# A change to a kernel

A Trainium2 kernel in raw Bass. Each change is traced through the code before it is run; then its result is given, and at the end why.

## The inputs

From the reference program:

~~~python
kernel_name = 'mk_flamingo_gated_d4_seqx_r8_579d6e'
~~~

The reference program's inputs, by name, type and shape:

~~~text
x: float32 [4, 256, 128]
ctx_1024: float32 [4, 64, 128]
mask_Bx1x1xS2_ff0: float32 [4, 1, 1, 64]
mask_SxS_bc0: bool [256, 256]
g_xattn: float32 [4]
g_ffn: float32 [4]
L0_xattn_query_kernel: float32 [16, 128, 64]
L0_xattn_key_kernel: float32 [16, 128, 64]
L0_xattn_value_kernel: float32 [16, 128, 64]
L0_xattn_projection_kernel: float32 [16, 64, 128]
L0_xattn_projection_bias: float32 [128]
L0_ffn_W1: float32 [512, 128]
L0_ffn_b1: float32 [512]
L0_ffn_W2: float32 [128, 512]
L0_ffn_b2: float32 [128]
L0_ffn_scale: float32 []
L1_xattn_WQ: float32 [128, 1024]
L1_xattn_bQ: float32 [1024]
L1_xattn_WK: float32 [128, 1024]
L1_xattn_bK: float32 [1024]
L1_xattn_WV: float32 [128, 1024]
L1_xattn_bV: float32 [1024]
L1_xattn_WO: float32 [1024, 128]
L1_xattn_bO: float32 [128]
L1_ffn_expert_tokens: float32 [8, 128]
L1_ffn_W1: float32 [8, 128, 512]
L1_ffn_b1: float32 [8, 512]
L1_ffn_W2: float32 [8, 512, 512]
L1_ffn_b2: float32 [8, 512]
L1_ffn_W3: float32 [8, 512, 128]
L1_ffn_b3: float32 [8, 128]
L2_xattn_Wq: float32 [128, 128]
L2_xattn_bq: float32 [128]
L2_xattn_Wk: float32 [128, 128]
L2_xattn_bk: float32 [128]
L2_xattn_Wv: float32 [128, 128]
L2_xattn_bv: float32 [128]
L2_ffn_gate_w: float32 [8, 128]
L2_ffn_gate_up_proj: float32 [8, 1024, 128]
L2_ffn_down_proj: float32 [8, 128, 512]
L3_xattn_Wq: float32 [128, 128]
L3_xattn_Wk: float32 [128, 128]
L3_xattn_Wv: float32 [128, 128]
L3_xattn_hist_W: float32 [128, 256]
L3_xattn_hist_b: float32 [256]
L3_xattn_hist_ln_g: float32 [256]
L3_xattn_hist_ln_b: float32 [256]
L3_xattn_ctx_W1: float32 [256, 64]
L3_xattn_ctx_b1: float32 [64]
L3_xattn_ctx_W2: float32 [64, 1]
L3_xattn_ctx_b2: float32 [1]
L3_xattn_kg_W1: float32 [256, 128]
L3_xattn_kg_b1: float32 [128]
L3_xattn_kg_ln_g: float32 [128]
L3_xattn_kg_ln_b: float32 [128]
L3_xattn_kg_W2: float32 [128, 144]
L3_xattn_kg_b2: float32 [144]
L3_xattn_proj_W: float32 [128, 128]
L3_xattn_proj_b: float32 [128]
L3_ffn_router_w: float32 [8, 128]
L3_ffn_gate_w: float32 [8, 128, 256]
L3_ffn_up_w: float32 [8, 128, 256]
L3_ffn_down_w: float32 [8, 256, 128]
~~~

## The kernel

This version passes the check below. Parts that the changes do not touch are left out, as marked.

~~~python
import numpy as np
import concourse.bass as bass
from concourse import mybir
from contextlib import ExitStack, nullcontext
F32 = mybir.dt.float32
BF16 = mybir.dt.bfloat16
I32 = mybir.dt.int32
U32 = mybir.dt.uint32
U8 = mybir.dt.uint8
ALU = mybir.AluOpType
ACT = mybir.ActivationFunctionType
AX = mybir.AxisListType.X
P = 128
B, S, D = 4, 256, 128
T = B * S
NT = T // P
C = 64
EPS = 1e-5
def idle_matmuls(pe, keep, bank, times):
    for _ in range(times):
        pe.matmul(bank[:, 0:P], keep.identity[:], keep.iota[:], start=True, stop=True)
class Tally:
    def __init__(self, sem):
        self.sem, self.n, self.top, self.mark = sem, 0, None, 0
    def add(self, instruction, by=1):
        instruction.then_inc(self.sem, by)
        self.n += by
        return instruction
# ... lines 29 to 35 left out
    def wait(self, engine):
        engine.wait_ge(self.sem, self.now())
# ... lines 38 to 70 left out
    def sb(self, name, shape, dtype=F32):
        return self.stack.enter_context(self.nc.sbuf_tensor(f"{self.name}_{name}", shape, dtype))
    def psum(self, name, shape, dtype=F32):
        return self.stack.enter_context(self.nc.psum_tensor(f"{self.name}_{name}", shape, dtype))
    def sem(self, name):
        self.sems.append(self.stack.enter_context(self.nc.semaphore(f"{self.name}_{name}")))
        return self.sems[-1]
# ... lines 78 to 81 left out
def row(ap):
    return ap.rearrange("(a n) -> a n", a=1)
def setup(nc, a, keep, heads0):
    with Scope(nc, "setup") as s:
# ... lines 86 to 88 left out
        with s.block() as block:
            @block.sync
            def _(sp):
# ... lines 92 to 96 left out
                sp.dma_start(gates_raw[:, 0:B], row(a["g_xattn"]).to_broadcast([P, B])).then_inc(gates_loaded, 16)
                sp.dma_start(gates_raw[:, B:2 * B], row(a["g_ffn"]).to_broadcast([P, B])).then_inc(gates_loaded, 16)
                sp.wait_ge(gates_loaded, 32)
            @block.gpsimd
# ... lines 101 to 107 stand in the diff
                pool.iota(keep.spare[:], pattern=[[P, TILES]], base=SPARE, channel_multiplier=1,
                          allow_small_or_imprecise_dtypes=True)
                pool.memset(keep.identity[:], 0.0).then_inc(zeroed, 1)
                pool.memset(keep.neg_half[:], -0.5).then_inc(keep.half_made, 1)
                pool.wait_ge(zeroed, 1)
                pool.affine_select(out=keep.identity[:], in_=keep.identity[:], compare_op=ALU.not_equal, fill=1.0,
                                   base=0, pattern=[[-1, P]], channel_multiplier=1).then_inc(identity_made, 1)
# ... lines 115 to 118 left out
class RowStats:
    def __init__(self, keep, s):
        self.keep = keep
        self.stats, self.moments = s.sb("stats", [P, NT, 6]), s.sb("moments", [P, NT, 2])
        self.var_eps, self.rstd = s.sb("var_eps", [P, NT]), s.sb("rstd", [P, NT])
        self.stats_made, self.moments_made = s.sem("stats_made"), s.sem("moments_made")
        self.var_ready, self.rstd_ready = s.sem("var_ready"), s.sem("rstd_ready")
    def vector(self, dve):
        dve.wait_ge(self.keep.x_loaded, 16)
        for t in range(NT):
            self.stats_of_tile(dve, t)
        self.join_stats(dve)
    def stats_of_tile(self, dve, t):
        dve.bn_stats(self.stats[:, t, :], self.keep.x[:, t, :]).then_inc(self.stats_made, 1)
    def join_stats(self, dve):
        for t in range(NT):
            dve.wait_ge(self.stats_made, t + 1)
            dve.bn_aggr(self.moments[:, t, :], self.stats[:, t, :]).then_inc(self.moments_made, 1)
        dve.wait_ge(self.moments_made, NT)
        dve.tensor_scalar(self.var_eps[:], self.moments[:, :, 1], EPS, None, ALU.add).then_inc(self.var_ready, 1)
    def gpsimd(self, pool):
        pool.wait_ge(self.keep.half_made, 1)
        pool.wait_ge(self.var_ready, 1)
        pool.tensor_tensor(self.rstd[:], self.var_eps[:], self.keep.neg_half[:, 0:NT], ALU.pow)\
            .then_inc(self.rstd_ready, 1)
class HeadWeights:
# ... lines 145 to 148 left out
        self.bias, self.lift = s.sb("bias", [P, 24]), s.sb("lift", [P, 8])
# ... lines 150 to 153 left out
    def load_half(self, sp, half):
        wq_t, wk, wv, wo = self.weights
        cols = slice(512 * half, 512 * half + 512)
        flat = [w[:].rearrange("r p d -> r (p d)") for w in (self.wq_t, self.wo)]
        sp.dma_start(self.wk[:, cols], wk[:, cols]).then_inc(self.loaded[half], 16)
        sp.dma_start(self.wv[:, cols], wv[:, cols]).then_inc(self.loaded[half], 16)
        sp.dma_start(flat[0][:, cols], wq_t[:, cols]).then_inc(self.loaded[half], 16)
        sp.dma_start(flat[1][:, cols], wo[:, cols]).then_inc(self.wo_loaded[half], 16)
    def load_bias(self, sp):
        if self.biases is not None:
            sp.dma_start(self.bias[:], self.biases).then_inc(self.bias_loaded, 16)
        sp.dma_start(self.out_bias_rows[:], row(self.out_bias).to_broadcast([P, D])).then_inc(self.out_bias_loaded, 16)
# ... lines 166 to 176 left out
def head_operands(nc, keep, name, w, scale, scores_rhs, values_rhs, norm, ps, warm, load_ahead=None, gates=None):
    pairs = 8
    with Scope(nc, name) as s:
        wq_t, wk, wv, wo, bias, biases = w.wq_t, w.wk, w.wv, w.wo, w.bias, w.biases is not None
# ... lines 181 to 184 left out
        sem = {n: s.sem(n) for n in names}
        norm.banks = ps[:, 0], ps[:, 1]
# ... lines 187 to 298 left out
        moments, rstd = rows.moments, rows.rstd
        xn = s.sb("xn", [P, NT, D])
# ... lines 301 to 313 left out
        sem = {n: s.sem(n) for n in names}
# ... lines 315 to 320 left out
                    pe.wait_ge(sem["xn_ready"], tiles[-1] + 1)
# ... lines 322 to 341 left out
                    pe.wait_ge(sem["exp_done"], (alone + 1) * (t + 1))
# ... lines 343 to 395 left out
                                       bias=lowest[:, t % 2, h:h + 1]).then_inc(sem["exp_done"], 1)
                    act.wait_ge(sem["centred"], t + 1)
                    act.activation(e[:, t % ring, alone:, :], e[:, t % ring, alone:, :], ACT.Exp)\
                        .then_inc(sem["exp_done"], 1)
# ... lines 400 to 419 left out
                                      ALU.subtract, ALU.mult).then_inc(sem["xn_ready"], 1)
# ... lines 421 to 431 left out
                        dve.wait_ge(sem["exp_done"], (alone + 1) * (t - 1))
# ... lines 433 to 462 left out
def wide_attention(nc, keep, name, scores_rhs, values_rhs, gate, norm, e, alone, next_heads=None):
    heads, pairs, ring = 16, 8, 3
    with Scope(nc, name) as s:
        xt = norm.xt
# ... lines 467 to 473 left out
        sem = {n: s.sem(n) for n in names}
        with s.block() as block:
# ... lines 476 to 537 left out
                    act.activation(e[:, t % ring, alone:, :], e[:, t % ring, alone:, :], ACT.Exp).then_inc(sem["exp_done"], 1)
# ... lines 539 to 551 left out
            def _(dve):
# ... lines 553 to 566 left out
                def invert(t):
                    if t >= NT:
                        return
                    dve.wait_ge(sem["exp_done"], t + 1)
# ... lines 571 to 576 left out
                    dve.reciprocal(inverse[:, t % 2, :], total[:, t % 2, :]).then_inc(sem["inverse_made"], 1)
# ... lines 578 to 597 left out
EXPERTS, CHOSEN = 8, 2
TILES = CHOSEN * NT + EXPERTS - 1
FIRST_ROW, SPARE = 1, 1 + CHOSEN * T
class Routes:
    def __init__(self, nc, s, name, before=0):
        self.gathers_before = [16 * before * len(range(u, TILES, 4)) for u in range(4)]
        self.scatters_after = [16 * (before + 1) * len(range(u, TILES, 4)) for u in range(4)]
        self.weight = s.sb(f"{name}_weight", [P, CHOSEN, NT])
        self.token_of, self.row_of = s.sb(f"{name}_token", [P, TILES], U32), s.sb(f"{name}_row", [P, TILES], U32)
# ... lines 607 to 695 stand in the diff
                    steps.wait(dve)
                dve.wait_ge(sem["logits_made"], 1)
                then(dve.tensor_copy(logits[:].rearrange("p t e -> p (t e)"), ps[:, 3, 0:NT * EXPERTS]))
                for t in range(NT):
                    steps.add(dve.max(best[:, t, :], logits[:, t, :]))
                steps.wait(dve)
                for t in range(NT):
# ... lines 703 to 709 stand in the diff
                                                best_f[:, k, :, None].to_broadcast([P, NT, EXPERTS]), ALU.is_equal))
# ... lines 711 to 766 stand in the diff
                steps.add(dve.tensor_scalar(routes.token_of[:], row_i[:], 1, None, ALU.logical_shift_right))
                then(dve.scalar_tensor_tensor(out=spare_row[:], in0=order, scalar=0.0, in1=keep.spare[:], op0=ALU.is_equal,
                                              op1=ALU.mult))
                steps.add(dve.tensor_tensor(routes.row_of[:], spare_row[:], order, ALU.add))
AHEAD = 4
def expert_index(engine, routes, j):
    return engine.value_load(routes.expert_of[0:1, bass.ds(j, 1)], min_val=0, max_val=EXPERTS - 1)
def move_tiles(pool, keep, sem, routes, slots, results, lag, beside=None):
# ... lines 775 to 777 left out
        pool.indirect_dma_start(routes.results, bass.IndirectOffsetOnAxis(ap=routes.row_of[:, j:j + 1], axis=0),
                                results[:, u, :], None).then_inc(keep.scattered[u], 16)
# ... lines 780 to 796 left out
def gelu_experts(nc, keep, name, routes, w, b1, b2, conv_weights, taps, load_ahead):
# ... lines 798 to 800 left out
    with Scope(nc, name) as s:
# ... lines 802 to 805 left out
        ps = s.psum("ps", [P, 6, 512])
# ... lines 807 to 811 left out
        sem = {n: s.sem(n) for n in names}
        with s.block() as block:
# ... lines 814 to 818 left out
            def _(pe):
                def turn_slots(j, u, round, first=False):
# ... lines 821 to 823 left out
                    pe.transpose(ps_x[:, 0:P], slots[:, u, :], keep.identity[:]).then_inc(sem["turned"], 1)
# ... lines 825 to 876 left out
            def _(act):
                def gelu(j, u, made, read, source, to, bias, done, first):
# ... lines 879 to 882 left out
                    for c in range(chunks):
                        act.activation(to[:, u, c, :], source[u][:, c * P:(c + 1) * P], ACT.Gelu,
                                       bias=bias[:, bass.ds(e * chunks + c, 1)]).then_inc(done, 1)
# ... lines 886 to 949 left out
        sem = {n: s.sem(n) for n in names}
# ... lines 951 to 1047 left out
    def __init__(self, keep, s, routes, out=None):
        self.keep, self.routes, self.out = keep, routes, out
# ... lines 1050 to 1055 left out
        rows = self.routes.results[FIRST_ROW:SPARE, :].rearrange("(t p k) d -> p t (k d)", k=CHOSEN, p=P)
# ... lines 1057 to 1060 left out
        x, routes = self.keep.x, self.routes
# ... lines 1062 to 1067 left out
    def add(self, block, rows=None):
        x = self.keep.x
        def stats(dve, t):
            dve.wait_ge(self.added, CHOSEN * (t + 1))
            rows.stats_of_tile(dve, t)
        @block.vector
        def _(dve):
            for t in range(NT):
                self.add_tile(dve, t)
                if rows and t:
                    stats(dve, t - 1)
            if rows:
                stats(dve, NT - 1)
                rows.join_stats(dve)
        if rows:
            block.gpsimd(rows.gpsimd)
        if self.out is not None:
            @block.sync
            def _(sp):
                self.load(sp)
                for b in range(B):
                    sp.wait_ge(self.added, 2 * CHOSEN * (b + 1))
                    sp.dma_start(self.out[b].rearrange("(u p) d -> p u d", p=P), x[:, 2 * b:2 * b + 2, :])\
                        .then_inc(self.stored, 16)
                sp.wait_ge(self.stored, 16 * B)
# ... lines 1093 to 1122 left out
        self.keep, self.w, self.taps = keep, w, taps
        self.eh, self.eh_t = s.sb("eh", [P, 2, wide]), s.sb("eh_t", [P, 2, 2, P])
        self.stats, self.moments, self.rstd = s.sb("eh_stats", [P, 2, 6]), s.sb("eh_moments", [P, 2, 2]), s.sb("eh_rstd", [P, 2, 1])
# ... lines 1126 to 1132 left out
        self.ones = s.sb("ones", [P, 2])
        self.ps = s.psum("ps_kernels", [P, 2, 512])
# ... lines 1135 to 1139 left out
        self.sem = {n: s.sem("k_" + n) for n in names}
        self.steps = Tally(self.sem["eh_steps"])
    def gpsimd(self, pool, n):
        sem, ones = self.sem, self.ones
        if n == 0:
            pool.memset(self.one[:], 1.0).then_inc(sem["ones_set"], 1)
            pool.memset(ones[:], 0.0).then_inc(sem["ones_set"], 1)
            pool.wait_ge(sem["ones_set"], 2)
            pool.memset(ones[0:C, 0:1], 1.0).then_inc(sem["ones_set"], 1)
            pool.memset(ones[C:P, 1:2], 1.0).then_inc(sem["ones_set"], 1)
        if n == 8:
            pool.wait_ge(sem["ones_set"], 4)
            pool.wait_ge(sem["var_ready"], 1)
            pool.tensor_tensor(self.rstd[:, :, 0], self.rstd[:, :, 0], self.keep.neg_half[:, 0:2], ALU.pow)\
                .then_inc(sem["rstd_ready"], 1)
        if n == 18:
            pool.wait_ge(sem["kp_var"], 1)
            pool.tensor_tensor(self.kp_rstd[:], self.kp_rstd[:], self.keep.neg_half[0:B, 0:1], ALU.pow)\
                .then_inc(sem["kp_rstd_ready"], 1)
    def tensor(self, pe, j):
        heads, wide, inner = 16, 2 * D, 64
        sem, w, ps, keep, eh = self.sem, self.w, self.ps, self.keep, self.eh
# ... lines 1162 to 1216 left out
    def scalar(self, act, j):
        inner, sem = 64, self.sem
        if j == 2:
            act.wait_ge(sem["gelu_in"], 1)
            act.activation(self.eh[:], self.eh[:], ACT.Gelu).then_inc(sem["eh_ready"], 1)
        if j == 4:
            act.wait_ge(sem["inner_made"], 1)
            act.wait_ge(self.w.ctx_loaded, 64)
            act.activation(self.inner_act[:], self.ps[0:inner, 0, 0:B * C], ACT.Gelu, bias=self.w.ctx_b1[:, 0:1])\
                .then_inc(sem["inner_ready"], 1)
        if j == 6:
            act.wait_ge(sem["aw_centred"], 1)
            act.activation(self.aw[:], self.aw[:], ACT.Exp).then_inc(sem["aw_exp"], 1)
        if j == 12:
            act.wait_ge(sem["kp_gelu_in"], 1)
            act.activation(self.kp[:], self.kp[:], ACT.Gelu).then_inc(sem["kp_ready"], 1)
        if j == 15:
            act.wait_ge(sem["k_centred"], 1)
            act.activation(self.softmaxed[:], self.softmaxed[:], ACT.Exp).then_inc(sem["k_exp"], 1)
    def vector(self, dve, j):
        heads, wide = 16, 2 * D
        sem, w, ps, eh, aw, kp, kernels, steps = self.sem, self.w, self.ps, self.eh, self.aw, self.kp, self.softmaxed, self.steps
        stats, moments, rstd = self.stats, self.moments, self.rstd
        def then(instruction):
            steps.add(instruction)
            steps.wait(dve)
# ... lines 1243 to 1254 left out
            dve.wait_ge(sem["rstd_ready"], 1)
# ... lines 1256 to 1322 left out
    scale = float(wide) ** -0.5
    with Scope(nc, name) as s:
        ps = s.psum("ps", [P, 8, 512])
        norm = Normed(s, keep, ps[:, 0], ps[:, 1], rows=rows)
# ... lines 1327 to 1343 left out
        sem = {n: s.sem(n) for n in names}
# ... lines 1345 to 1396 left out
                            pe.wait_ge(sem["spread"], b + 1)
# ... lines 1398 to 1414 left out
                            pe.wait_ge(sem["exp_done"], 2 * (n + 1))
# ... lines 1416 to 1444 left out
                                           accum_out=total[:, u:u + 1]).then_inc(sem["exp_done"], 1)
# ... lines 1446 to 1452 left out
                    def then(instruction):
                        steps.add(instruction)
                        steps.wait(dve)
# ... lines 1456 to 1468 left out
                            .then_inc(sem["spread"], 1)
# ... lines 1470 to 1521 left out
        ones, off = s.sb("ones", [P, 1]), s.sb("off", [P, 1])
        names = ["loaded", "ones_set", "causal_set", "causal_made", "steps", "off_ready", "off_counted", "flagged"]
        sem = {n: s.sem(n) for n in names}
# ... lines 1525 to 1542 left out
                steps = Tally(sem["steps"])
# ... lines 1544 to 1557 left out
        self.proj, self.bias = s.sb("proj", [P, D]), s.sb("bias", [P, D])
# ... lines 1559 to 1563 left out
def conv_attention_causal(nc, a, keep, name, w, taps, gate, rows):
    heads, wide, R, G, Q = 16, 8, 4, 4, 32
    minus_max, far = 3 * wide, 3 * wide + 1
    scale = float(wide) ** -0.5
# ... lines 1568 to 1572 left out
    with Scope(nc, name) as s:
        ps = s.psum("ps", [P, 8, 512])
        norm = Normed(s, keep, ps[:, 0], ps[:, 1], True, rows)
        xt = norm.xt
        wqv, wk, proj, bias = w.wqv, w.wk, w.proj, w.bias
# ... lines 1578 to 1605 left out
        sem = {n: s.sem(n) for n in names}
# ... lines 1607 to 1615 left out
        def read_of(what, half, which=0):
# ... lines 1617 to 1624 left out
        with s.block() as block:
# ... lines 1626 to 1795 left out
                            pe.wait_ge(sem["exp_done"], 2 * u + half)
# ... lines 1797 to 1812 left out
                        pe.wait_ge(sem["exp_done"], 2 * u + 2)
# ... lines 1814 to 1847 left out
            def _(act):
                with act.If(keep.mask_is_odd(act) < 1):
# ... lines 1850 to 1852 left out
                    for n, (what, at, which, reader) in enumerate(jobs):
# ... lines 1854 to 1862 left out
                        if what == "rows":
                            parts = bank(n).rearrange("p (x w h d) -> p x w h d", x=2, w=2, h=heads)
                            for x in range(2):
                                act.activation(q_rows[:, at, :, x * wide:(x + 1) * wide], parts[:, x, 0], ACT.Copy,
                                               scale=scale).then_inc(sem["rows_turned"], 1)
# ... lines 1868 to 1906 left out
                            .then_inc(sem["exp_done"], 1)
# ... lines 1908 to 1926 left out
            def _(dve):
                with dve.If(keep.mask_is_odd(dve) < 1):
# ... lines 1929 to 1945 left out
                    for n, (what, at, which, reader) in enumerate(jobs):
# ... lines 1947 to 1949 left out
                        if what == "keys":
# ... lines 1951 to 1956 left out
                            for b in range(2 * at, 2 * at + 2):
                                done = key_steps.add(dve.scalar_tensor_tensor(
# ... lines 1959 to 1987 left out
                    def maximum(u):
# ... lines 1989 to 2000 left out
                        if t:
                            top_steps.add(dve.tensor_tensor(top[:, u], top[:, u], top[:, u - 1], ALU.min))
                            top_steps.wait(dve)
# ... lines 2004 to 2010 left out
                    def mix(unit):
# ... lines 2012 to 2020 left out
                        dve.reciprocal(inverse[:, m], sums[:, m % 2, :, wide]).then_inc(sem["inverted"], 1)
# ... lines 2022 to 2042 left out
class Keep:
    def __init__(self, nc, s):
        self.x = s.sb("x", [P, NT, D])
        self.ctx_t = s.sb("ctx_t", [P, B * C])
        self.identity = s.sb("identity", [P, P])
# ... lines 2048 to 2056 stand in the diff
        self.gathered = [s.gpsimd_dma_sem(f"gathered{u}") for u in range(4)]
        self.scattered = [s.gpsimd_dma_sem(f"scattered{u}") for u in range(4)]
    def mask_is_odd(self, engine):
        return engine.value_load(self.odd_mask[0:1, 0:1], min_val=0, max_val=1)
class LatentWeights:
# ... lines 2062 to 2066 left out
    def load(self, a, sp):
# ... lines 2068 to 2074 left out
        sp.dma_start(self.out_bias[:], row(a["L2_xattn_bv"]).to_broadcast([P, D])).then_inc(self.loaded, 16)
def latent_operands(nc, keep, name, w, scores_rhs, values_rhs, scale, gate, load_results):
    heads = 16
    wide = D // heads
    with Scope(nc, name) as s:
# ... lines 2080 to 2083 left out
        ps = s.psum("ps", [P, 3, 512])
# ... lines 2085 to 2087 left out
        sem = {n: s.sem(n) for n in names}
        with s.block() as block:
            block.sync(load_results)
            @block.gpsimd
            def _(pool):
                pool.memset(head_mask[:], 1.0).then_inc(sem["ones_set"], 1)
                pool.wait_ge(sem["ones_set"], 1)
                pool.affine_select(out=head_mask[:], in_=head_mask[:], compare_op=ALU.is_ge, fill=0.0, base=0,
                                   pattern=[[-wide, heads]], channel_multiplier=1).then_inc(sem["lower_cut"], 1)
                pool.wait_ge(sem["lower_cut"], 1)
                pool.affine_select(out=head_mask[:], in_=head_mask[:], compare_op=ALU.is_ge, fill=0.0, base=wide - 1,
                                   pattern=[[wide, heads]], channel_multiplier=-1).then_inc(sem["mask_made"], 1)
# ... lines 2100 to 2108 left out
                pool.tensor_scalar(gated_bias[:], w.out_bias[:], gate, None, ALU.mult).then_inc(sem["bias_gated"], 1)
# ... lines 2110 to 2157 left out
class Normed:
    def __init__(self, s, keep, bank_a, bank_b, padded=False, rows=None, xn=None, lift=0.0):
        self.keep, self.banks, self.padded, self.lift = keep, (bank_a, bank_b), padded, lift
        self.xn, self.xt = s.sb("xn", [P, NT, D]) if xn is None else xn, s.sb("xt", [P, B, S + 2] if padded else [P, NT, P])
        self.rows, self.rows_given = rows or RowStats(keep, s), rows is not None
        self.xn_ready, self.xn_turned, self.xt_ready = s.sem("xn_ready"), s.sem("xn_turned"), s.sem("xt_ready")
    def vector(self, dve):
        rows = self.rows
        if not self.rows_given:
            rows.vector(dve)
        dve.wait_ge(rows.rstd_ready, 1)
        for t in range(NT):
            self.normalise(dve, t)
    def normalise(self, dve, t):
        dve.tensor_scalar(self.xn[:, t, :], self.keep.x[:, t, :], self.rows.moments[:, t, 0:1], self.rows.rstd[:, t:t + 1],
                          ALU.subtract, ALU.mult).then_inc(self.xn_ready, 1)
    def gpsimd(self, pool):
        if not self.rows_given:
            self.rows.gpsimd(pool)
    def tensor(self, pe):
        for t in range(NT):
            pe.wait_ge(self.xn_ready, t + 1)
            mm = pe.transpose(self.banks[t // 4][:, (t % 4) * P:(t % 4 + 1) * P], self.xn[:, t, :],
                              self.keep.identity[:])
            if t % 4 == 3:
                mm.then_inc(self.xn_turned, 1)
    def scalar(self, act):
        for n in range(2):
            act.wait_ge(self.xn_turned, n + 1)
            if self.padded:
                act.activation(self.xt[:, 2 * n:2 * n + 2, 1:S + 1], self.banks[n].rearrange("p (b k) -> p b k", b=2),
                               ACT.Copy).then_inc(self.xt_ready, 1)
            else:
                act.activation(self.xt[:, 4 * n:4 * n + 4, :].rearrange("p t k -> p (t k)"), self.banks[n][:],
                               ACT.Copy, bias=self.lift).then_inc(self.xt_ready, 1)
# ... lines 2193 to 2195 left out
        self.b1, self.b2, self.scale = s.sb("b1", [P, 4]), s.sb("b2", [P, D]), s.sb("scale", [P, 1])
# ... lines 2197 to 2203 left out
def lora_ffn(nc, a, keep, name, w, gate):
    with Scope(nc, name) as s:
        ps = s.psum("ps", [P, 8, 512])
        norm = Normed(s, keep, ps[:, 0], ps[:, 1])
        w1_t, w2_t, b1, b2, scale = w.w1_t, w.w2_t, w.b1, w.b2, w.scale
# ... lines 2209 to 2213 left out
        sem = {n: s.sem(n) for n in names}
# ... lines 2215 to 2317 left out
def program(nc, a, out):
    with Scope(nc, "keep") as s:
        keep = Keep(nc, s)
        latent = LatentWeights(s)
        taps = s.sb("taps", [P, B, 16, TAPS])
        def gate(kind, layer):
            return keep.gates[:, B * kind + layer:B * kind + layer + 1]
        with Scope(nc, "experts1") as own:
            w = GeluWeights(own)
            with Scope(nc, "heads1") as early:
                heads1 = HeadWeights(early, [a[f"L1_heads_{n}"] for n in ("wq_t", "wk", "wv", "wo")],
                                     a["L1_heads_biases"], a["L1_xattn_bO"])
# ... lines 2330 to 2335 stand in the diff
                    load_gelu_weights(a, w, sp)
                with Scope(nc, "attention0") as q:
                    heads0 = HeadWeights(q, [a[f"L0_heads_{n}"] for n in ("wq_t", "wk", "wv", "wo")],
                                         None, a["L0_xattn_projection_bias"])
                    scores_rhs, values_rhs = q.sb("scores_rhs", [P, B, 16 * C]), q.sb("values_rhs", [P, B, 8, D])
                    rows = RowStats(keep, q)
                    e, warm = q.sb("e", [P, 3, 16, C]), q.sb("warm", [P, 1])
                    norm = Normed(q, keep, None, None, rows=rows,
                                  xn=e[:, 2].rearrange("p h k -> p (h k)").rearrange("p (t d) -> p t d", d=D))
# ... lines 2345 to 2355 left out
                with Scope(nc, "attention1") as q:
# ... lines 2357 to 2359 left out
                    norm = Normed(q, keep, None, None, rows=rows, lift=1.0,
                                  xn=e[:, 2].rearrange("p h k -> p (h k)").rearrange("p (t d) -> p t d", d=D))
                    with Together(nc), Scope(nc, "entry1") as own1:
                        ps = own1.psum("ps", [P, 8, 512])
                        head_operands(nc, keep, "operands1", heads1, 0.125, scores_rhs, values_rhs, norm, ps, warm)
# ... lines 2365 to 2371 stand in the diff
        with Scope(nc, "experts23") as own:
            w_in3, w_out3 = own.sb("w_in3", [P, EXPERTS, 512]), own.sb("w_out3", [P, EXPERTS, 2, D])
            loaded3, rows3 = own.sem("loaded3"), RowStats(keep, own)
            causal_weights = CausalWeights(own)
            with Scope(nc, "experts2") as experts2:
                w_in2, w_out2 = experts2.sb("w_in2", [P, EXPERTS, 1024]), experts2.sb("w_out2", [P, EXPERTS, 4, D])
# ... lines 2378 to 2387 left out
                with Scope(nc, "attention2") as q:
                    scores_rhs, values_rhs = q.sb("scores_rhs", [P, B, 16 * C]), q.sb("values_rhs", [P, B, 8, 18])
                    rows = RowStats(keep, q)
                    with Together(nc) as block, Scope(nc, "combine1") as c:
                        combine = Combine(keep, c, keep.routes[0])
                        latent_operands(nc, keep, "operands2", latent, scores_rhs, values_rhs, 8 ** -0.5, gate(0, 2), combine.load)
# ... lines 2394 to 2400 stand in the diff
                    block.sync(combine.load)
# ... lines 2402 to 2408 stand in the diff
                combine.add(block)
def laid_out(inputs):
# ... lines 2411 to 2447 left out
~~~

## The check

Each version is built for the chip and then run in the instruction-level simulator with its race detector on. The run must end, and the outputs must be finite and agree with the reference within bounds. A version can fail by a data race, a semaphore race, a deadlock, NaN or inf, wrong values, a read of memory that it has not written, or a refusal by the build. The simulator fills memory that was never written with NaN and refuses most reads of bytes that still belong to an earlier tile. The race detector takes semaphore waits and drains, with what follows from them, as order. Queue order serves between TensorE's matmuls and transposes, except in the row-tile case below; on another engine it does not order a compute instruction's write after an earlier compute instruction's read, whatever the distance. It also counts as data races, when nothing orders them, two engines on one PSUM bank and 32-partition quadrant, reads included; two matmuls from different row tiles of one tiling mode into one bank and quadrant; and two Pool instructions in which different Q7 cores both read or both write the same 16 partitions, the cores being counted from each operand's start partition. A wait on an engine's compute instruction covers its earlier compute instructions. Most reads of SBUF or PSUM bytes last written under another tensor's name are refused, padding included.

## Change 1, to the kernel above

~~~diff
--- before.py
+++ after.py
@@ -101,7 +101,7 @@
             def _(pool):
                 pool.iota(keep.iota[:], pattern=[[1, P]], base=0, channel_multiplier=0,
                           allow_small_or_imprecise_dtypes=True)
-                pool.iota(keep.iota_tiles[:], pattern=[[P, NT]], base=0, channel_multiplier=0,
+                pool.iota(keep.iota_tiles[:], pattern=[[P, TILES]], base=0, channel_multiplier=0,
                           allow_small_or_imprecise_dtypes=True)
                 pool.iota(keep.row[:], pattern=[[1, CHOSEN], [CHOSEN * P, NT]], base=FIRST_ROW, channel_multiplier=CHOSEN,
                           allow_small_or_imprecise_dtypes=True)
@@ -607,89 +607,116 @@
         self.expert_of = s.sb(f"{name}_expert", [P, TILES], I32)
         self.tokens = nc.dram_tensor(f"{name}_tokens", [T, D], F32, kind="Internal").ap()
         self.results = nc.dram_tensor(f"{name}_results", [SPARE + TILES * P, D], F32, kind="Internal").ap()
-def route(nc, keep, name, routes, router, gate, weighted, load_ahead=None):
+def route(nc, keep, name, routes, router_t, gate, weighted, load_ahead=None):
     with Scope(nc, name) as s:
         ps = s.psum("ps", [P, 6, 512])
-        norm = Normed(s, keep, ps[:, 0], ps[:, 1])
-        router_t = s.sb("router_t", [P, EXPERTS])
+        rows = RowStats(keep, s)
+        xt, xn, below_mean = s.sb("xt", [P, NT, P]), s.sb("xn", [P, NT, D]), s.sb("below_mean", [P, NT])
+        centring, router = s.sb("centring", [P, P]), s.sb("router", [P, EXPERTS])
         logits, best = s.sb("logits", [P, NT, EXPERTS]), s.sb("best", [P, NT, 8])
         best_at, best_f = s.sb("best_at", [P, NT, 8], U32), s.sb("best_f", [P, CHOSEN, NT])
-        chosen, any_chosen = s.sb("chosen", [P, CHOSEN, NT, EXPERTS]), s.sb("any_chosen", [P, NT, EXPERTS])
-        before = s.sb("before", [P, P])
-        ones = s.sb("ones", [P, P])
-        pad = 4
-        run = [s.sb(f"run{n}", [P, pad + NT, EXPERTS]) for n in range(2)]
-        ends = [s.sb(f"ends{n}", [P, pad + EXPERTS]) for n in range(2)]
-        counts = s.sb("counts", [P, NT, EXPERTS])
+        chosen, any_chosen = s.sb("chosen", [P, CHOSEN, NT, EXPERTS]), s.sb("any_chosen", [P, NT, EXPERTS], BF16)
+        before, ones = s.sb("before", [P, P]), s.sb("ones", [P, P])
+        before_bf, ones_bf = s.sb("before_bf", [P, P], BF16), s.sb("ones_bf", [P, P], BF16)
+        lower, ends = s.sb("lower", [P, EXPERTS, EXPERTS]), s.sb("ends", [P, EXPERTS])
         over, used = s.sb("over", [P, EXPERTS, EXPERTS]), s.sb("used", [P, EXPERTS])
-        rank, slot_of = s.sb("rank", [P, NT, EXPERTS]), s.sb("slot_of", [P, NT, EXPERTS])
-        picked, slot_f = s.sb("picked", [P, CHOSEN, NT, EXPERTS]), s.sb("slot_f", [P, CHOSEN, NT])
-        slot_i = s.sb("slot_i", [P, 3, CHOSEN * NT], I32)
+        spread, slot_of = s.sb("spread", [P, EXPERTS, EXPERTS]), s.sb("slot_of", [P, NT, EXPERTS])
+        picked = s.sb("picked", [P, CHOSEN, NT, EXPERTS])
+        slot_i = s.sb("slot_i", [P, 2, CHOSEN * NT], I32)
         row_i, spare_row = s.sb("row_i", [P, TILES], U32), s.sb("spare_row", [P, TILES])
         place_f = s.sb("place_f", [P, 2, CHOSEN * NT])
         at_row = s.sb("at_row", [P, CHOSEN * NT, P], mybir.dt.float16)
         is_tile = s.sb("is_tile", [P, CHOSEN * NT, TILES])
         at_tile = s.sb("at_tile", [P, CHOSEN * NT, TILES], mybir.dt.float16)
         past, expert_f = s.sb("past", [P, TILES, EXPERTS - 1]), s.sb("expert_f", [P, TILES])
-        gap, grown, denominator = (s.sb(n, [P, NT]) for n in ("gap", "grown", "denominator"))
+        gap, gap_scaled, grown, denominator = (s.sb(n, [P, NT]) for n in ("gap", "gap_scaled", "grown", "denominator"))
         base = s.sb("base", [P, EXPERTS])
-        names = ["router_loaded", "logits_made", "chosen_ready",
+        names = ["x_turned", "x_kept", "xn_ready", "centring_made", "router_made", "router_kept", "offset_made",
+                 "logits_made", "chosen_ready",
                  "counted", "steps", "gap_ready", "exp_done", "tokens_stored", "order_ready", "order_made",
                  "tables_set", "cut"]
         sem = {n: s.sem(n) for n in names}
         with s.block() as block:
             @block.sync
             def _(sp):
-                sp.dma_start(router_t[:], router).then_inc(sem["router_loaded"], 16)
-                sp.wait_ge(norm.xn_ready, NT)
-                sp.dma_start(routes.tokens.rearrange("(t p) d -> p t d", p=P), norm.xn[:])\
+                sp.wait_ge(sem["xn_ready"], NT)
+                sp.dma_start(routes.tokens.rearrange("(t p) d -> p t d", p=P), xn[:])\
                     .then_inc(sem["tokens_stored"], 16)
                 if load_ahead:
                     load_ahead(sp)
                 sp.wait_ge(sem["tokens_stored"], 16)
             @block.gpsimd
             def _(pool):
-                norm.gpsimd(pool)
+                pool.tensor_scalar(centring[:], keep.identity[:], -1.0 / P, None, ALU.add).then_inc(sem["centring_made"], 1)
                 pool.memset(ones[:], 1.0).then_inc(sem["tables_set"], 1)
-                for n in range(2):
-                    pool.memset(run[n][:, 0:pad, :], 0.0).then_inc(sem["tables_set"], 1)
-                    pool.memset(ends[n][:, 0:pad], 0.0).then_inc(sem["tables_set"], 1)
-                pool.wait_ge(sem["tables_set"], 5)
+                pool.memset(lower[:], 1.0).then_inc(sem["tables_set"], 1)
+                rows.gpsimd(pool)
+                pool.wait_ge(rows.rstd_ready, 1)
+                pool.tensor_tensor(below_mean[:], rows.moments[:, :, 0], rows.rstd[:], ALU.mult)\
+                    .then_inc(sem["offset_made"], 1)
+                pool.wait_ge(sem["offset_made"], 1)
+                pool.tensor_scalar(below_mean[:], below_mean[:], -1.0, None, ALU.mult).then_inc(sem["offset_made"], 1)
+                pool.wait_ge(sem["tables_set"], 2)
                 pool.affine_select(out=before[:], in_=ones[:], compare_op=ALU.is_gt, fill=0.0, base=0,
                                    pattern=[[1, P]], channel_multiplier=-1).then_inc(sem["cut"], 1)
+                pool.affine_select(out=lower[:], in_=lower[:], compare_op=ALU.is_gt, fill=0.0, base=0,
+                                   pattern=[[1, EXPERTS], [-1, EXPERTS]], channel_multiplier=0).then_inc(sem["cut"], 1)
+                pool.tensor_copy(ones_bf[:], ones[:]).then_inc(sem["cut"], 1)
+                pool.wait_ge(sem["cut"], 3)
+                pool.tensor_copy(before_bf[:], before[:]).then_inc(sem["cut"], 1)
             @block.tensor
             def _(pe):
-                idle_matmuls(pe, keep, ps[:, 2], 16)
-                norm.tensor(pe)
-                pe.wait_ge(sem["router_loaded"], 16)
+                for t in range(NT):
+                    mm = pe.transpose(ps[:, t // 4, (t % 4) * P:(t % 4 + 1) * P], keep.x[:, t, :], keep.identity[:])
+                    if t % 4 == 3:
+                        mm.then_inc(sem["x_turned"], 1)
+                pe.wait_ge(keep.routers_loaded, 48)
+                pe.wait_ge(sem["centring_made"], 1)
+                pe.matmul(ps[:, 2, 0:EXPERTS], centring[:], router_t, start=True, stop=True).then_inc(sem["router_made"], 1)
+                pe.wait_ge(sem["router_kept"], 1)
                 for t in range(NT):
                     if t % 4 == 0:
-                        pe.wait_ge(norm.xt_ready, 1 + t // 4)
-                    mm = pe.matmul(ps[:, 3, t * EXPERTS:(t + 1) * EXPERTS], norm.xt[:, t, :], router_t[:],
-                                   start=True, stop=True)
+                        pe.wait_ge(sem["x_kept"], 1 + t // 4)
+                    mm = pe.matmul(ps[:, 3, t * EXPERTS:(t + 1) * EXPERTS], xt[:, t, :], router[:], start=True, stop=True)
                 mm.then_inc(sem["logits_made"], 1)
                 idle_matmuls(pe, keep, ps[:, 2], 10)
                 pe.wait_ge(sem["chosen_ready"], 1)
-                pe.wait_ge(sem["cut"], 1)
-                flat = any_chosen[:].rearrange("p t e -> p (t e)")
-                pe.matmul(ps[:, 4, 0:NT * EXPERTS], before[:], flat, start=True, stop=True)
-                pe.matmul(ps[:, 4, 256:256 + NT * EXPERTS], ones[:], flat, start=True, stop=True)\
-                    .then_inc(sem["counted"], 1)
+                pe.wait_ge(sem["cut"], 4)
+                chosen_before = ps[:, 4, 0:(NT + 1) * EXPERTS].rearrange("p (t e) -> p t e", e=EXPERTS)
+                pe.matmul(chosen_before[:, 0:NT, :], before_bf[:], any_chosen[:], start=True, stop=True)
+                pe.matmul(chosen_before[:, NT, :], ones_bf[:], any_chosen[:, NT - 1, :], start=True, stop=False,
+                          skip_group_check=True)
+                for t in range(NT - 1):
+                    mm = pe.matmul(chosen_before[:, t + 1:, :], ones_bf[:],
+                                   any_chosen[:, t, None, :].to_broadcast([P, NT - t, EXPERTS]), start=False,
+                                   stop=(t == NT - 2), skip_group_check=True)
+                mm.then_inc(sem["counted"], 1)
                 idle_matmuls(pe, keep, ps[:, 2], 30)
-                pe.wait_ge(sem["order_ready"], 1)
                 for n in range(CHOSEN * NT):
+                    if n % NT == 0:
+                        pe.wait_ge(sem["order_ready"], 1 + n // NT)
                     mm = pe.matmul(ps[:, 5, 0:TILES], at_row[:, n, :], at_tile[:, n, :], start=(n == 0),
                                    stop=(n == CHOSEN * NT - 1))
                 mm.then_inc(sem["order_made"], 1)
             @block.scalar
             def _(act):
-                norm.scalar(act)
+                for n in range(2):
+                    act.wait_ge(sem["x_turned"], n + 1)
+                    act.activation(xt[:, 4 * n:4 * n + 4, :].rearrange("p t k -> p (t k)"), ps[:, n], ACT.Copy)\
+                        .then_inc(sem["x_kept"], 1)
+                    if n == 0:
+                        act.wait_ge(sem["router_made"], 1)
+                        act.activation(router[:], ps[:, 2, 0:EXPERTS], ACT.Copy).then_inc(sem["router_kept"], 1)
+                act.wait_ge(sem["offset_made"], 2)
+                for t in range(NT):
+                    act.activation(xn[:, t, :], keep.x[:, t, :], ACT.Identity, bias=below_mean[:, t:t + 1],
+                                   scale=rows.rstd[:, t:t + 1]).then_inc(sem["xn_ready"], 1)
                 if weighted:
                     act.wait_ge(sem["gap_ready"], 1)
-                    act.activation(grown[:], gap[:], ACT.Exp).then_inc(sem["exp_done"], 1)
+                    act.activation(grown[:], gap_scaled[:], ACT.Exp).then_inc(sem["exp_done"], 1)
             @block.vector
             def _(dve):
-                norm.vector(dve)
+                rows.vector(dve)
                 steps = Tally(sem["steps"])
                 def then(instruction):
                     steps.add(instruction)
@@ -703,7 +730,7 @@
                     steps.add(dve.max_index(best_at[:, t, :], best[:, t, :], logits[:, t, :]))
                 steps.wait(dve)
                 if weighted:
-                    dve.tensor_tensor(gap[:], best[:, :, 1], best[:, :, 0], ALU.subtract).then_inc(sem["gap_ready"], 1)
+                    steps.add(dve.tensor_tensor(gap[:], best[:, :, 1], best[:, :, 0], ALU.subtract))
                 then(dve.tensor_copy(best_f[:], best_at[:, :, 0:CHOSEN].rearrange("p t k -> p k t")))
                 for k in range(CHOSEN):
                     steps.add(dve.tensor_tensor(chosen[:, k], keep.iota[:, None, 0:EXPERTS].to_broadcast([P, NT, EXPERTS]),
@@ -711,56 +738,53 @@
                 steps.wait(dve)
                 dve.tensor_tensor(any_chosen[:], chosen[:, 0], chosen[:, 1], ALU.add).then_inc(sem["chosen_ready"], 1)
                 if weighted:
+                    dve.wait_ge(rows.rstd_ready, 1)
+                    dve.tensor_tensor(gap_scaled[:], gap[:], rows.rstd[:], ALU.mult).then_inc(sem["gap_ready"], 1)
+                dve.wait_ge(sem["counted"], 1)
+                dve.wait_ge(sem["tables_set"], 2)
+                dve.wait_ge(sem["cut"], 2)
+                then(dve.tensor_tensor(over[:], ps[:, 4, NT * EXPERTS:(NT + 1) * EXPERTS, None].to_broadcast([P, EXPERTS, NT]),
+                                       keep.iota_tiles[:, None, 0:NT].to_broadcast([P, EXPERTS, NT]), ALU.is_gt))
+                then(dve.tensor_reduce(used[:], over[:], AX, ALU.add))
+                then(dve.tensor_tensor(spread[:], lower[:], used[:, None, :].to_broadcast([P, EXPERTS, EXPERTS]), ALU.mult))
+                then(dve.tensor_reduce(base[:], spread[:], AX, ALU.add))
+                then(dve.scalar_tensor_tensor(out=slot_of[:], in0=base[:, None, :].to_broadcast([P, NT, EXPERTS]),
+                                              scalar=float(P), in1=ps[:, 4, 0:NT * EXPERTS].rearrange(
+                                                  "p (t e) -> p t e", e=EXPERTS), op0=ALU.mult, op1=ALU.add))
+                for k in range(CHOSEN):
+                    steps.add(dve.tensor_tensor(picked[:, k], chosen[:, k], slot_of[:], ALU.mult))
+                steps.wait(dve)
+                then(dve.tensor_reduce(slot_i[:, 0, :].rearrange("p (k t) -> p k t", k=CHOSEN), picked[:], AX, ALU.add))
+                then(dve.tensor_scalar(slot_i[:, 1, :], slot_i[:, 0, :], P - 1, None, ALU.bitwise_and))
+                steps.add(dve.tensor_copy(place_f[:, 1, :], slot_i[:, 1, :]))
+                then(dve.tensor_tensor(place_f[:, 0, :], slot_i[:, 0, :], slot_i[:, 1, :], ALU.subtract))
+                n = CHOSEN * NT
+                then(dve.tensor_tensor(is_tile[:], keep.iota_tiles[:, None, :].to_broadcast([P, n, TILES]),
+                                       place_f[:, 0, :, None].to_broadcast([P, n, TILES]), ALU.is_equal))
+                steps.add(dve.tensor_tensor(at_tile[:], is_tile[:], keep.row[:, :, None].to_broadcast([P, n, TILES]), ALU.mult))
+                for half in range(CHOSEN):
+                    of = slice(NT * half, NT * half + NT)
+                    if half == 0:
+                        steps.wait(dve)
+                    dve.tensor_tensor(at_row[:, of, :], keep.iota[:, None, :].to_broadcast([P, NT, P]),
+                                      place_f[:, 1, of, None].to_broadcast([P, NT, P]), ALU.is_equal)\
+                        .then_inc(sem["order_ready"], 1)
+                steps.add(dve.tensor_tensor(ends[:], base[:], used[:], ALU.add))
+                steps.wait(dve)
+                then(dve.tensor_tensor(past[:], keep.iota[:, 0:TILES, None].to_broadcast([P, TILES, EXPERTS - 1]),
+                                       ends[:, None, 0:EXPERTS - 1].to_broadcast([P, TILES, EXPERTS - 1]),
+                                       ALU.is_ge))
+                then(dve.tensor_reduce(expert_f[:], past[:], AX, ALU.add))
+                steps.add(dve.tensor_copy(routes.expert_of[:], expert_f[:]))
+                if weighted:
                     dve.wait_ge(sem["exp_done"], 1)
                     then(dve.tensor_scalar(denominator[:], grown[:], 1.0, None, ALU.add))
-                    then(dve.reciprocal(gap[:], denominator[:]))
-                    then(dve.tensor_scalar(routes.weight[:, 0, :], gap[:], gate, None, ALU.mult))
+                    then(dve.reciprocal(gap_scaled[:], denominator[:]))
+                    then(dve.tensor_scalar(routes.weight[:, 0, :], gap_scaled[:], gate, None, ALU.mult))
                     steps.add(dve.tensor_tensor(routes.weight[:, 1, :], grown[:], routes.weight[:, 0, :], ALU.mult))
                 else:
                     steps.add(dve.tensor_scalar(routes.weight[:], keep.neg_half[:, 0:CHOSEN * NT].rearrange(
                         "p (k t) -> p k t", k=CHOSEN), gate, -1.0, ALU.mult, ALU.mult))
-                dve.wait_ge(sem["counted"], 1)
-                dve.wait_ge(sem["tables_set"], 5)
-                then(dve.tensor_copy(run[0][:, pad:, :].rearrange("p t e -> p (t e)"), ps[:, 4, 256:256 + NT * EXPERTS]))
-                then(dve.tensor_tensor(run[1][:, pad:, :], run[0][:, pad:, :], run[0][:, pad - 1:-1, :], ALU.add))
-                steps.add(dve.tensor_copy(counts[:], run[0][:, pad:, :]))
-                steps.wait(dve)
-                then(dve.tensor_tensor(run[0][:, pad:, :], run[1][:, pad:, :], run[1][:, pad - 2:-2, :], ALU.add))
-                then(dve.tensor_tensor(run[1][:, pad:, :], run[0][:, pad:, :], run[0][:, pad - 4:-4, :], ALU.add))
-                then(dve.tensor_tensor(over[:], run[1][:, pad + NT - 1, :, None].to_broadcast([P, EXPERTS, NT]),
-                                       keep.iota_tiles[:, None, 0:NT].to_broadcast([P, EXPERTS, NT]), ALU.is_gt))
-                then(dve.tensor_reduce(used[:], over[:], AX, ALU.add))
-                then(dve.tensor_copy(ends[0][:, pad:], used[:]))
-                then(dve.tensor_tensor(ends[1][:, pad:], ends[0][:, pad:], ends[0][:, pad - 1:-1], ALU.add))
-                then(dve.tensor_tensor(ends[0][:, pad:], ends[1][:, pad:], ends[1][:, pad - 2:-2], ALU.add))
-                then(dve.tensor_tensor(ends[1][:, pad:], ends[0][:, pad:], ends[0][:, pad - 4:-4], ALU.add))
-                then(dve.tensor_tensor(base[:], ends[1][:, pad:], used[:], ALU.subtract))
-                then(dve.tensor_tensor(rank[:], run[1][:, pad:, :], counts[:], ALU.subtract))
-                then(dve.tensor_tensor(rank[:].rearrange("p t e -> p (t e)"), rank[:].rearrange("p t e -> p (t e)"),
-                                       ps[:, 4, 0:NT * EXPERTS], ALU.add))
-                then(dve.scalar_tensor_tensor(out=slot_of[:], in0=base[:, None, :].to_broadcast([P, NT, EXPERTS]),
-                                              scalar=float(P), in1=rank[:], op0=ALU.mult, op1=ALU.add))
-                for k in range(CHOSEN):
-                    steps.add(dve.tensor_tensor(picked[:, k], chosen[:, k], slot_of[:], ALU.mult))
-                steps.wait(dve)
-                then(dve.tensor_reduce(slot_f[:], picked[:], AX, ALU.add))
-                flat_slot = slot_f[:].rearrange("p k t -> p (k t)")
-                then(dve.tensor_copy(slot_i[:, 0, :], flat_slot))
-                steps.add(dve.tensor_scalar(slot_i[:, 1, :], slot_i[:, 0, :], 7, None, ALU.logical_shift_right))
-                then(dve.tensor_scalar(slot_i[:, 2, :], slot_i[:, 0, :], P - 1, None, ALU.bitwise_and))
-                then(dve.tensor_copy(place_f[:], slot_i[:, 1:3, :]))
-                n = CHOSEN * NT
-                steps.add(dve.tensor_tensor(at_row[:], keep.iota[:, None, :].to_broadcast([P, n, P]),
-                                            place_f[:, 1, :, None].to_broadcast([P, n, P]), ALU.is_equal))
-                then(dve.tensor_tensor(is_tile[:], keep.iota[:, None, 0:TILES].to_broadcast([P, n, TILES]),
-                                       place_f[:, 0, :, None].to_broadcast([P, n, TILES]), ALU.is_equal))
-                dve.tensor_tensor(at_tile[:], is_tile[:], keep.row[:, :, None].to_broadcast([P, n, TILES]), ALU.mult)\
-                    .then_inc(sem["order_ready"], 1)
-                then(dve.tensor_tensor(past[:], keep.iota[:, 0:TILES, None].to_broadcast([P, TILES, EXPERTS - 1]),
-                                       ends[1][:, None, pad:pad + EXPERTS - 1].to_broadcast([P, TILES, EXPERTS - 1]),
-                                       ALU.is_ge))
-                then(dve.tensor_reduce(expert_f[:], past[:], AX, ALU.add))
-                steps.add(dve.tensor_copy(routes.expert_of[:], expert_f[:]))
                 dve.wait_ge(sem["order_made"], 1)
                 order = ps[:, 5, 0:TILES]
                 then(dve.tensor_scalar(row_i[:], order, -float(FIRST_ROW), 0.0, ALU.add, ALU.max))
@@ -2048,9 +2072,10 @@
         self.gates = s.sb("gates", [P, 2 * B])
         self.neg_half = s.sb("neg_half", [P, 16])
         self.iota = s.sb("iota", [P, P])
-        self.iota_tiles = s.sb("iota_tiles", [P, NT])
+        self.iota_tiles = s.sb("iota_tiles", [P, TILES])
         self.row, self.spare = s.sb("row", [P, CHOSEN * NT]), s.sb("spare", [P, TILES])
-        self.odd_mask = s.sb("odd_mask", [1, 1], I32)
+        self.odd_mask, self.routers = s.sb("odd_mask", [1, 1], I32), s.sb("routers", [P, 3, EXPERTS])
+        self.routers_loaded = s.sem("routers_loaded")
         self.x_loaded, self.ctx_loaded = s.sem("x_loaded"), s.sem("ctx_loaded")
         self.half_made, self.gates_made = s.sem("half_made"), s.sem("gates_made")
         self.routes = [Routes(nc, s, f"ffn{n + 1}", n) for n in range(3)]
@@ -2330,6 +2355,8 @@
                 lora = LoraWeights(early)
                 def load_layer1(sp):
                     lora.load(a, sp)
+                    for n in range(3):
+                        sp.dma_start(keep.routers[:, n, :], a[f"router{n + 1}_t"]).then_inc(keep.routers_loaded, 16)
                     heads1.load_half(sp, 0)
                     heads1.load_half(sp, 1)
                     heads1.load_bias(sp)
@@ -2365,7 +2392,7 @@
                     wide_attention(nc, keep, "core1", scores_rhs, values_rhs, gate(0, 1), norm, e, 8)
             with Scope(nc, "kernels") as conv:
                 conv_weights = ConvWeights(conv)
-                route(nc, keep, "route1", keep.routes[0], a["router1_t"], gate(1, 1), False,
+                route(nc, keep, "route1", keep.routes[0], keep.routers[:, 0, :], gate(1, 1), False,
                       lambda sp: conv_weights.load(a, sp))
                 gelu_experts(nc, keep, "experts1", keep.routes[0], w, w.b[:, 0:32], w.b[:, 32:64], conv_weights, taps,
                              lambda sp: latent.load(a, sp))
@@ -2394,7 +2421,7 @@
                         combine.add(block, rows)
                     latent_attention(nc, keep, "core2", scores_rhs, values_rhs, latent.score_bias, rows,
                                      (latent.wq[:], latent.bias_q[:]), 8 ** -0.5, 8, load_layers23)
-                route(nc, keep, "route2", keep.routes[1], a["router2_t"], gate(1, 2), True)
+                route(nc, keep, "route2", keep.routes[1], keep.routers[:, 1, :], gate(1, 2), True)
                 with Together(nc) as block, Scope(nc, "combine2") as c:
                     combine = Combine(keep, c, keep.routes[1])
                     gated_experts(nc, keep, "gated2", keep.routes[1], w_in2, w_out2, loaded2, 32)
@@ -2402,7 +2429,7 @@
                     combine.add(block, rows3)
             conv_attention_any_mask(nc, a, keep, "masked3", taps, gate(0, 3), rows3)
             conv_attention_causal(nc, a, keep, "causal3", causal_weights, taps, gate(0, 3), rows3)
-            route(nc, keep, "route3", keep.routes[2], a["router3_t"], gate(1, 3), True)
+            route(nc, keep, "route3", keep.routes[2], keep.routers[:, 2, :], gate(1, 3), True)
             with Together(nc) as block, Scope(nc, "combine3") as c:
                 combine = Combine(keep, c, keep.routes[2], out)
                 gated_experts(nc, keep, "gated3", keep.routes[2], w_in3, w_out3, loaded3, 48)
~~~

### Trace

1. The hunks in order.
 - Setup: `keep.iota_tiles` is generated over TILES = 23 columns instead of 8.
 - `route` header and allocation: takes `router_t` as an AP. It uses `RowStats` directly and adds `xt`, `xn`, `below_mean`, `centring`, `router`, bf16 `before_bf`/`ones_bf`/`any_chosen`, `lower`, `spread` and `gap_scaled`. `run`, `counts`, `rank` and `slot_f` go. New semaphores include `x_turned`, `x_kept`, `router_made`, `router_kept`, `offset_made`.
 - Pool: centring matrix, negated mean times rstd, triangular tables, bf16 copies.
 - PE: raw x transposes into banks 0 and 1, router into bank 2, logits into bank 3, counts into bank 4, order into bank 5 in two waits.
 - ACT: copies `xt` and `router`, and makes `xn`.
 - DVE: gap scaled later; base, slots, order and expert tables rewritten.
 - `Keep`: wider `iota_tiles`, `routers` and its semaphore. `load_layer1`: three router DMAs. Three call sites pass slices of `routers`.

2. `iota_tiles` is [P, 23] and holds 0, 128, ..., 2816. The DVE slices `0:NT` and the full width are both written in setup. Every read is under that name, so this closes.

3. Does each router arrive? Three DMAs add 16 each, and PE waits `routers_loaded` ≥ 48, the full count. Later routes see the same standing 48. The slice `routers[:, n, :]` is [128, 8], matching `centring` over 128 partitions.

4. Algebra of the new normalisation. `centring` = identity − 1/128, so the bank 2 product is the router less its column mean. Logits are then (x − mean)·router without rstd. A positive rstd keeps each row's ranking, and `gap_scaled = gap * rstd` restores the difference. For tokens, ACT computes x·rstd + `below_mean`, where Pool leaves −mean·rstd. The values agree.

5. Order on Pool and ACT. Pool reads `moments` after `var_ready`, which DVE issues after waiting `moments_made` ≥ 8. `offset_made` reaches 1, Pool waits for it, then it reaches 2, and ACT waits for 2. `xn_ready` reaches 8 before SP stores. The in-place `lower` cut follows `tables_set` ≥ 2. `before_bf` follows `cut` ≥ 3, and PE waits for 4. DVE needs only `lower`, the second `cut` increment, and waits for 2.

6. Can PE and ACT block each other? PE posts `x_turned` 1 and 2, then `router_made`, and waits `router_kept`. ACT takes `x_turned` 1, posts `x_kept` 1, takes `router_made`, posts `router_kept`, then handles bank 1. PE waits `x_kept` 1 at t = 0 and 2 at t = 4. There is no cycle. Idle matmuls on bank 2 follow the `router_kept` wait, so ACT's read of bank 2 is over.

7. Bank 4 by hand. `chosen_before` covers fp32 columns 0:72 as nine blocks of 8. The first matmul writes blocks 0..7 (columns 0..63) with `start=True, stop=True`, giving within-tile counts. The second writes block 8 (columns 64..71): `ones_bf[:], any_chosen[:, NT - 1, :], start=True, stop=False`. All outputs span 128 partitions, hence all four quadrants. Does the second start touch the first result?

8. The Trainium skill (PSUM) says a starting matmul clears the written bits of its whole 2 KiB bank over the quadrants written, leaving data in place, and that a later non-starting matmul overwrites wherever a bit is clear. So after the second matmul, columns 0..63 keep data but have clear bits; only 64..71 are set.

9. Loop over t. At t = 0 the output is blocks 1..8 with `start=False`. Blocks 1..7 are clear, so they are overwritten with tile 0's totals; block 8 adds. At t = 3 the output is blocks 4..8, all set now, so they add. At t = 6 blocks 7 and 8 add. Final state: block 0 holds right within-tile counts, block 8 the right total over eight tiles, and blocks 1..7 only the sums of earlier tiles. The within-tile term of tiles 1..7 is lost. `skip_group_check=True` on the matmuls from the second on leaves no check to object.

10. Consequence. `over` and `used` read block 8, so `base` is right. `slot_of` for tile 1 is `base * 128` plus tile 0's total for the expert, identical on all partitions. The 256 choices of tile 1 over 8 experts must fall on at most 8 slots, so some slot receives at least 32.

11. The order matmul accumulates `at_row` times `at_tile`. A slot shared by tokens receives the sum of their `keep.row` + P-independent contribution: is the partition included? `keep.row` has `channel_multiplier=CHOSEN`, base 1, pattern steps 1 and 256. For tile 1 each row is between 257 and 512. At least 32 of them sum to at least 32·257 = 8224.

12. Then `row_i` = order − 1 is at least 8223 and `token_of` = `row_i >> 1` at least 4111, while `tokens` has T = 1024 rows. `row_of` for such a slot is at least 8224, while `results` has 2049 + 2944 = 4993 rows. The printed scatter carries no bounds argument. The gather call is among left-out lines, and it comes first.

13. Remaining places. `tensor_reduce` writes int32 `slot_i` from exact small integers; the Trainium skill does not say that a build refuses this. Slot minus (slot & 127) is a multiple of 128, matching `iota_tiles`. `at_tile` completes at `steps.wait` before the first `at_row` half. PE waits `order_ready` 1 at n = 0 and 2 at n = 8. `place_f` row 1 was waited for by the following `then`. `gap_scaled` is rewritten only after `exp_done`. `lower` times `used`, summed over the inner axis, gives the exclusive prefix. These close.

14. Weighing: synchronisation appears complete. The second starting matmul in bank 4 destroys seven tiles' within-tile ranks on every schedule. The resulting indices lie far outside the token and result tables, so an out-of-bounds indirect access in the first expert layer is expected first.

Verdict before the run: it reads memory that it has not written, or goes out of bounds (chance of passing: 8 in 100).

### Result

The version was refused by the build.

~~~text
ValueError: Not accumulating in float32! This might be a precision bug. Fix or silence `with nc.allow_low_precision(reason=...):`
  line 2473, in kernel: program(nc, a, out)
  line 2395, in program: route(nc, keep, "route1", keep.routes[0], keep.routers[:, 0, :], gate(1, 1), False,
  line 717, in route: @block.vector
  line 757, in _: then(dve.tensor_reduce(slot_i[:, 0, :].rearrange("p (k t) -> p k t", k=CHOSEN), picked[:], AX, ALU.add))
~~~

## Trying a fix

The message refuses line 757 of `route`, the `tensor_reduce` with `ALU.add` from `picked` into `slot_i[:, 0, :]`. `slot_i` is allocated as `I32`, and the build wants a reduction accumulated in float32. The change set this off by dropping `slot_f` and its `tensor_copy`. A repair can reduce into float32 and then convert. `place_f[:, 0, :]` is float32, has the 16 values and is free until the later subtract, so no new tile is needed. The other printed reductions of `route` write `used`, `base` and `expert_f`, all float32. Behind this stands the fault of steps 7 to 9: the second `start=True` in bank 4 clears the bits of columns 0 to 63. The first matmul already cleared columns 64 to 71, so `start=False` there overwrites them correctly.

~~~diff
--- before.py
+++ after.py
@@ -685,5 +685,5 @@
                 chosen_before = ps[:, 4, 0:(NT + 1) * EXPERTS].rearrange("p (t e) -> p t e", e=EXPERTS)
                 pe.matmul(chosen_before[:, 0:NT, :], before_bf[:], any_chosen[:], start=True, stop=True)
-                pe.matmul(chosen_before[:, NT, :], ones_bf[:], any_chosen[:, NT - 1, :], start=True, stop=False,
+                pe.matmul(chosen_before[:, NT, :], ones_bf[:], any_chosen[:, NT - 1, :], start=False, stop=False,
                           skip_group_check=True)
                 for t in range(NT - 1):
@@ -755,5 +755,6 @@
                     steps.add(dve.tensor_tensor(picked[:, k], chosen[:, k], slot_of[:], ALU.mult))
                 steps.wait(dve)
-                then(dve.tensor_reduce(slot_i[:, 0, :].rearrange("p (k t) -> p k t", k=CHOSEN), picked[:], AX, ALU.add))
+                then(dve.tensor_reduce(place_f[:, 0, :].rearrange("p (k t) -> p k t", k=CHOSEN), picked[:], AX, ALU.add))
+                then(dve.tensor_copy(slot_i[:, 0, :], place_f[:, 0, :]))
                 then(dve.tensor_scalar(slot_i[:, 1, :], slot_i[:, 0, :], P - 1, None, ALU.bitwise_and))
                 steps.add(dve.tensor_copy(place_f[:, 1, :], slot_i[:, 1, :]))
~~~

The sum now lands in float32, and the copy turns exact small integers into `slot_i`. `then` orders reduce, copy and the later overwrite of `place_f[:, 0, :]`, and `Tally` counts the added step. With one start in bank 4, block 8 is overwritten and every later term adds, so all ranks survive. No space is added. Remaining risks are a build objection to the int32 subtract into float32, or a difference hidden in left-out lines. Chance of passing: 82 in 100.

The patched version passed the check.

The run confirms that the build accepts the float32 reduction with its conversion, and that the int32 subtract the forecast feared is accepted; the patched version was not run on a chip. The patch cures the fault for the check. The `start=False` hunk rests on the PSUM rule, since no run tested it alone. Given up is the merged cast: one more DVE instruction and wait. A separate float32 tile would serve instead of `place_f`.

## Why change 1 failed

The rule comes from the builder's message: an adding reduction has to accumulate in float32, unless it stands under a context that allows low precision. Before the change the sum went to a float32 tile and a separate copy made the integers. The slot numbers stay below 23 · 128 = 2944, far under 2^24, to which the Trainium skill's VectorE page calls its fp32 arithmetic exact. The check therefore goes by the output dtype and not by any error in these values.

For the second fault, the rule is that no second start may come in a bank and quadrant while columns written there earlier are still to be accumulated onto. Before the change both count matmuls in bank 4 also started, but nothing accumulated onto the first one's columns afterwards, so its cleared bits did no harm.

On a chip. The build refuses this version, so no program exists and nothing reaches a chip.

The trace in hindsight. Step 13 went wrong. It looked at the deciding line, "`tensor_reduce` writes int32 `slot_i` from exact small integers", and closed it. Exact values were taken as enough, although the check counts any refusal by the build as a failure. Three printed facts pointed there: the `I32` of `slot_i`, the `ALU.add`, and the removed pair that reduced into `slot_f` and then copied.

Step 14 then ranked a run-time failure first, but the build stopped before any run. The fault of steps 7 to 12 was therefore never run by itself. By the PSUM rule the reasoning of those steps holds, and the recount gives the same 8224, 4111 and 4993. The patched version mends it together with the reduction, so its pass does not show what that fault alone would have produced.

To carry over. When a change folds a cast into an adding `tensor_reduce`, check the output's allocated dtype against the builder's float32 accumulation rule, even where the sums are small exact integers.
